# Synchronisation of the vector engine's last-layer stage (hidden2, y_sb) in the hand-scheduled DLRM tower

A Trainium2 kernel in raw Bass, reviewed for correctness before it was run.

## The reference

~~~python
import numpy as np
import jax
import jax.numpy as jnp
def _softmax(x, axis=-1):
    return jax.nn.softmax(x, axis=axis)
def _gelu(x):
    return jax.nn.gelu(x, approximate=True)
def _silu(x):
    return jax.nn.silu(x)
def _sigmoid(x):
    return jax.nn.sigmoid(x)
def _layernorm(x, axis=-1, eps=1e-05):
    m = jnp.mean(x, axis=axis, keepdims=True)
    v = jnp.var(x, axis=axis, keepdims=True)
    return (x - m) / jnp.sqrt(v + eps)
def _scatter_add(tgt, idx, src, axis=0):
    return tgt.at[idx].add(src)
def _segment_sum(src, seg, n):
    return jax.ops.segment_sum(src, seg, n)
kernel_name = 'mk_dlrm_tower_d1_rec_r8_b9d384'
def setup_inputs(seed: int=0):
    np.random.seed(seed)
    _w = jnp.asarray
    def _rec_inputs():
        import jax
        import jax.numpy as jnp
        _tk = jax.random.key(seed)
        dense_ctx = jax.random.normal(jax.random.fold_in(_tk, 190), (2048, 16), jnp.float32)
        ids = jnp.stack([jax.random.randint(jax.random.fold_in(_tk, 200 + f), (2048,), 0, v, jnp.int32) for f, v in enumerate([1250, 12500, 1000, 1250, 1000, 1000, 1000, 1250, 1000, 1000, 1250, 1250, 12500, 12500, 1000, 12500, 12500, 1250, 1000, 12500, 1250, 12500, 12500, 1250, 1000, 1250, 1000, 1000, 1250, 1000, 1000, 1250])], axis=1)
        tbl_0 = 0.05 * jax.random.normal(jax.random.fold_in(_tk, 500 + 0), (1250, 256), jnp.float32)
        tbl_1 = 0.05 * jax.random.normal(jax.random.fold_in(_tk, 500 + 1), (12500, 256), jnp.float32)
        tbl_2 = 0.05 * jax.random.normal(jax.random.fold_in(_tk, 500 + 2), (1000, 256), jnp.float32)
        tbl_3 = 0.05 * jax.random.normal(jax.random.fold_in(_tk, 500 + 3), (1250, 256), jnp.float32)
        tbl_4 = 0.05 * jax.random.normal(jax.random.fold_in(_tk, 500 + 4), (1000, 256), jnp.float32)
        tbl_5 = 0.05 * jax.random.normal(jax.random.fold_in(_tk, 500 + 5), (1000, 256), jnp.float32)
        tbl_6 = 0.05 * jax.random.normal(jax.random.fold_in(_tk, 500 + 6), (1000, 256), jnp.float32)
        tbl_7 = 0.05 * jax.random.normal(jax.random.fold_in(_tk, 500 + 7), (1250, 256), jnp.float32)
        tbl_8 = 0.05 * jax.random.normal(jax.random.fold_in(_tk, 500 + 8), (1000, 256), jnp.float32)
        tbl_9 = 0.05 * jax.random.normal(jax.random.fold_in(_tk, 500 + 9), (1000, 256), jnp.float32)
        tbl_10 = 0.05 * jax.random.normal(jax.random.fold_in(_tk, 500 + 10), (1250, 256), jnp.float32)
        tbl_11 = 0.05 * jax.random.normal(jax.random.fold_in(_tk, 500 + 11), (1250, 256), jnp.float32)
        tbl_12 = 0.05 * jax.random.normal(jax.random.fold_in(_tk, 500 + 12), (12500, 256), jnp.float32)
        tbl_13 = 0.05 * jax.random.normal(jax.random.fold_in(_tk, 500 + 13), (12500, 256), jnp.float32)
        tbl_14 = 0.05 * jax.random.normal(jax.random.fold_in(_tk, 500 + 14), (1000, 256), jnp.float32)
        tbl_15 = 0.05 * jax.random.normal(jax.random.fold_in(_tk, 500 + 15), (12500, 256), jnp.float32)
        tbl_16 = 0.05 * jax.random.normal(jax.random.fold_in(_tk, 500 + 16), (12500, 256), jnp.float32)
        tbl_17 = 0.05 * jax.random.normal(jax.random.fold_in(_tk, 500 + 17), (1250, 256), jnp.float32)
        tbl_18 = 0.05 * jax.random.normal(jax.random.fold_in(_tk, 500 + 18), (1000, 256), jnp.float32)
        tbl_19 = 0.05 * jax.random.normal(jax.random.fold_in(_tk, 500 + 19), (12500, 256), jnp.float32)
        tbl_20 = 0.05 * jax.random.normal(jax.random.fold_in(_tk, 500 + 20), (1250, 256), jnp.float32)
        tbl_21 = 0.05 * jax.random.normal(jax.random.fold_in(_tk, 500 + 21), (12500, 256), jnp.float32)
        tbl_22 = 0.05 * jax.random.normal(jax.random.fold_in(_tk, 500 + 22), (12500, 256), jnp.float32)
        tbl_23 = 0.05 * jax.random.normal(jax.random.fold_in(_tk, 500 + 23), (1250, 256), jnp.float32)
        tbl_24 = 0.05 * jax.random.normal(jax.random.fold_in(_tk, 500 + 24), (1000, 256), jnp.float32)
        tbl_25 = 0.05 * jax.random.normal(jax.random.fold_in(_tk, 500 + 25), (1250, 256), jnp.float32)
        tbl_26 = 0.05 * jax.random.normal(jax.random.fold_in(_tk, 500 + 26), (1000, 256), jnp.float32)
        tbl_27 = 0.05 * jax.random.normal(jax.random.fold_in(_tk, 500 + 27), (1000, 256), jnp.float32)
        tbl_28 = 0.05 * jax.random.normal(jax.random.fold_in(_tk, 500 + 28), (1250, 256), jnp.float32)
        tbl_29 = 0.05 * jax.random.normal(jax.random.fold_in(_tk, 500 + 29), (1000, 256), jnp.float32)
        tbl_30 = 0.05 * jax.random.normal(jax.random.fold_in(_tk, 500 + 30), (1000, 256), jnp.float32)
        tbl_31 = 0.05 * jax.random.normal(jax.random.fold_in(_tk, 500 + 31), (1250, 256), jnp.float32)
        _rk = jax.random.fold_in(_tk, 7)
        W_top1 = 0.0441942 * jax.random.normal(jax.random.fold_in(_tk, 801), (512, 512), jnp.float32)
        W_top2 = 0.0441942 * jax.random.normal(jax.random.fold_in(_tk, 802), (512, 256), jnp.float32)
        W_top3 = 0.0625 * jax.random.normal(jax.random.fold_in(_tk, 803), (256, 1), jnp.float32)
        b_top1 = jnp.zeros((512,), jnp.float32)
        b_top2 = jnp.zeros((256,), jnp.float32)
        return (dense_ctx, ids, tbl_0, tbl_1, tbl_2, tbl_3, tbl_4, tbl_5, tbl_6, tbl_7, tbl_8, tbl_9, tbl_10, tbl_11, tbl_12, tbl_13, tbl_14, tbl_15, tbl_16, tbl_17, tbl_18, tbl_19, tbl_20, tbl_21, tbl_22, tbl_23, tbl_24, tbl_25, tbl_26, tbl_27, tbl_28, tbl_29, tbl_30, tbl_31, W_top1, b_top1, W_top2, b_top2, W_top3)
    dense_ctx, ids, tbl_0, tbl_1, tbl_2, tbl_3, tbl_4, tbl_5, tbl_6, tbl_7, tbl_8, tbl_9, tbl_10, tbl_11, tbl_12, tbl_13, tbl_14, tbl_15, tbl_16, tbl_17, tbl_18, tbl_19, tbl_20, tbl_21, tbl_22, tbl_23, tbl_24, tbl_25, tbl_26, tbl_27, tbl_28, tbl_29, tbl_30, tbl_31, W_top1, b_top1, W_top2, b_top2, W_top3 = _rec_inputs()
    def _L0_rec_setup():
        import jax, jax.numpy as jnp
        import numpy as np
        B, N, D = (1024, 32, 256)
        key = jax.random.key(seed)
        x = jax.random.normal(key, (B, N, D), dtype=jnp.float32)
        return {'x': x}
    _L0_rec_all = _L0_rec_setup()
    _L0_rec_in = {k: v for k, v in _L0_rec_all.items() if k in ()}
    del _L0_rec_all
    return {'dense_ctx': dense_ctx, 'ids': ids, 'tbl_0': tbl_0, 'tbl_1': tbl_1, 'tbl_2': tbl_2, 'tbl_3': tbl_3, 'tbl_4': tbl_4, 'tbl_5': tbl_5, 'tbl_6': tbl_6, 'tbl_7': tbl_7, 'tbl_8': tbl_8, 'tbl_9': tbl_9, 'tbl_10': tbl_10, 'tbl_11': tbl_11, 'tbl_12': tbl_12, 'tbl_13': tbl_13, 'tbl_14': tbl_14, 'tbl_15': tbl_15, 'tbl_16': tbl_16, 'tbl_17': tbl_17, 'tbl_18': tbl_18, 'tbl_19': tbl_19, 'tbl_20': tbl_20, 'tbl_21': tbl_21, 'tbl_22': tbl_22, 'tbl_23': tbl_23, 'tbl_24': tbl_24, 'tbl_25': tbl_25, 'tbl_26': tbl_26, 'tbl_27': tbl_27, 'tbl_28': tbl_28, 'tbl_29': tbl_29, 'tbl_30': tbl_30, 'tbl_31': tbl_31, 'W_top1': W_top1, 'b_top1': b_top1, 'W_top2': W_top2, 'b_top2': b_top2, 'W_top3': W_top3}
def reference(dense_ctx, ids, tbl_0, tbl_1, tbl_2, tbl_3, tbl_4, tbl_5, tbl_6, tbl_7, tbl_8, tbl_9, tbl_10, tbl_11, tbl_12, tbl_13, tbl_14, tbl_15, tbl_16, tbl_17, tbl_18, tbl_19, tbl_20, tbl_21, tbl_22, tbl_23, tbl_24, tbl_25, tbl_26, tbl_27, tbl_28, tbl_29, tbl_30, tbl_31, W_top1, b_top1, W_top2, b_top2, W_top3):
    import jax
    import jax.numpy as jnp
    def _L0_rec_ref(x):
        import jax, jax.numpy as jnp
        import numpy as np
        B, N, D = (1024, 32, 256)
        b, n, d = x.shape
        iu, ju = jnp.triu_indices(n, k=1)
        dots = jnp.einsum('bnd,bmd->bnm', x, x)
        return dots[:, iu, ju]
    e = jnp.stack([tbl_0[ids[:, 0]], tbl_1[ids[:, 1]], tbl_2[ids[:, 2]], tbl_3[ids[:, 3]], tbl_4[ids[:, 4]], tbl_5[ids[:, 5]], tbl_6[ids[:, 6]], tbl_7[ids[:, 7]], tbl_8[ids[:, 8]], tbl_9[ids[:, 9]], tbl_10[ids[:, 10]], tbl_11[ids[:, 11]], tbl_12[ids[:, 12]], tbl_13[ids[:, 13]], tbl_14[ids[:, 14]], tbl_15[ids[:, 15]], tbl_16[ids[:, 16]], tbl_17[ids[:, 17]], tbl_18[ids[:, 18]], tbl_19[ids[:, 19]], tbl_20[ids[:, 20]], tbl_21[ids[:, 21]], tbl_22[ids[:, 22]], tbl_23[ids[:, 23]], tbl_24[ids[:, 24]], tbl_25[ids[:, 25]], tbl_26[ids[:, 26]], tbl_27[ids[:, 27]], tbl_28[ids[:, 28]], tbl_29[ids[:, 29]], tbl_30[ids[:, 30]], tbl_31[ids[:, 31]]], axis=1)
    z = _L0_rec_ref(e)
    z = z.reshape(z.shape[0], -1)
    h = jnp.concatenate([z, dense_ctx], axis=1)
    h = jnp.maximum(h @ W_top1 + b_top1, 0.0)
    h = jnp.maximum(h @ W_top2 + b_top2, 0.0)
    y = h @ W_top3
    return y
_drawn_inputs = setup_inputs
def setup_inputs(seed=0):
    import zlib
    import numpy as np
    out = dict(_drawn_inputs(seed))
    spreads = {'b_top1': (0.0, 0.1), 'b_top2': (0.0, 0.1)}
    factors = {}
    for name, (base, spread) in spreads.items():
        noise = np.random.default_rng([zlib.crc32(name.encode()), seed]).standard_normal(out[name].shape)
        drawn = base * np.exp(spread * noise) if base else spread * noise
        out[name] = jnp.asarray(drawn.astype(out[name].dtype))
    for name, factor in factors.items():
        out[name] = (out[name] * factor).astype(out[name].dtype)
    return out
~~~

## The kernel before

This version failed with a data race:

~~~text
RaceCondition: Single-core race (core 0)
WRITE(hidden2) without proper synchronization with prior op READ(hidden2) which is DVE instruction #1201, but this WRITE is only synchronized with DVE instructions through #1200.
Prior Instruction I-3086 : DVE TensorReduce wait:S[y_out]>=208 out=[dt.float32@y_sb0_set:[[1, 128], [1, 1]]] in=[dt.float32@hidden2_set:[[256, 128], [1, 256]]] op=AluOpType.add axis=AxisListType.X  update:S[y_done]++1
Current Instruction I-3088 : DVE TensorTensor wait:S[h2_done]>=16 out=[dt.float32@hidden2_set:[[256, 128], [1, 256]]] in=[dt.float32@bank_a_set:[[512, 128], [1, 256]], dt.float32@b2_sb_set:[[256, 128], [1, 256]]] op=AluOpType.add  update:S[h2_kept]++1
~~~

~~~python
from contextlib import ExitStack
import numpy as np
import concourse.bass as bass
import concourse.mybir as mybir
FIELDS = 32
D = 256
P = 128
BATCH = 2048
CONTEXT = 16
HALF = FIELDS // 2
PAIRS = FIELDS * (FIELDS - 1) // 2
CYCLIC = FIELDS * (HALF - 1)
HIDDEN1 = 512
HIDDEN2 = 256
SMALL_ROWS = 1000
SMALL_FIELDS = [2, 4, 5, 6]
SMALL = len(SMALL_FIELDS)
SLOTS = SMALL_FIELDS + [f for f in range(FIELDS) if f not in SMALL_FIELDS]
def pair_order():
    upper = np.zeros((FIELDS, FIELDS), np.int64)
    rows, cols = np.triu_indices(FIELDS, k=1)
    upper[rows, cols] = upper[cols, rows] = np.arange(PAIRS)
    upper = upper[np.ix_(SLOTS, SLOTS)]
    order = [upper[i, (i + k) % FIELDS] for i in range(FIELDS) for k in range(1, HALF)]
    order += [upper[i, i + HALF] for i in range(HALF)]
    order += list(range(PAIRS, PAIRS + CONTEXT))
    return np.array(order)
def dlrm_tower(nc, dense_ctx, ids, small_ids, tables, w1, b1, w2, b2, w3, out):
    fp32 = mybir.dt.float32
    fp32r = mybir.dt.float32r
    int32 = mybir.dt.int32
    ALU = mybir.AluOpType
    ACT = mybir.ActivationFunctionType
    TILES = BATCH // P
    CHUNKS = D // P
    TURNED = 4
    STEPS = FIELDS // TURNED
    LAST_DVE = 4
    LAST_DVE_0 = 2
    BLOCK = 32
    DB = P // BLOCK
    QUADS = P // FIELDS
    GROUPS = P // QUADS
    PORTIONS = 8
    GPP = GROUPS // PORTIONS
    FEATURES = PAIRS + CONTEXT
    COLS = FIELDS - 1
    KC = FEATURES // P
    M1 = HIDDEN1 // P
    ZROW = FIELDS + HALF
    SUB = 8
    SP = SMALL_ROWS // SUB
    AT_ONCE = SMALL // 2
    PAIR_OF = {3: 0, 4: 1, 5: 0, 6: 0, 7: 1}
    PICKS = 3
    LOADED = 5
    ctx = ExitStack()
    with ctx:
        def sbuf(name, shape, dt=fp32):
            return ctx.enter_context(nc.sbuf_tensor(name, shape, dt))
        def psum(name, shape):
            return ctx.enter_context(nc.psum_tensor(name, shape, fp32))
        def sem(name):
            return ctx.enter_context(nc.semaphore(name))
        row_ids = [sbuf(f"row_ids{i}", [P, FIELDS], int32) for i in range(2)]
        ids_across = sbuf("ids_across", [SP, AT_ONCE, 2 * P], int32)
        sub_row = sbuf("sub_row", [SP, SUB], int32)
        one_hot = sbuf("one_hot", [SP, SUB, AT_ONCE, 2 * P], fp32r)
        small = sbuf("small", [SP, SMALL, SUB, 2, D], fp32r)
        rows = sbuf("rows", [P, FIELDS - SMALL, D])
        turned = [sbuf(f"turned{i}", [P, CHUNKS, P, FIELDS]) for i in range(2)]
        ahead = sbuf("ahead", [P, CHUNKS, P, AT_ONCE])
        gram_sb = sbuf("gram_sb", [P, GROUPS, COLS])
        products = sbuf("products", [P, COLS * (ZROW + 1)])
        features = sbuf("features", [P, FEATURES])
        features_t = sbuf("features_t", [P, KC, P])
        hidden1 = sbuf("hidden1", [P, M1, P])
        hidden2 = sbuf("hidden2", [P, HIDDEN2])
        y_sb = [sbuf(f"y_sb{i}", [P, 1]) for i in range(2)]
        w1_sb = sbuf("w1_sb", [P, KC, HIDDEN1])
        w2_sb = sbuf("w2_sb", [P, M1, HIDDEN2])
        w3_sb = sbuf("w3_sb", [P, HIDDEN2])
        b1_sb = sbuf("b1_sb", [P, M1])
        b2_sb = sbuf("b2_sb", [P, HIDDEN2])
        ident = sbuf("ident", [P, P])
        work_ps = [psum(f"work_ps{i}", [P, 2, 512]) for i in range(2)]
        gram_banks = [psum(f"gram_ps{i}", [P, GPP * P]) for i in range(2)]
        bank_a = psum("bank_a", [P, KC * P])
        bank_b = psum("bank_b", [P, M1 * P])
        row_ids_in = [sem(f"row_ids_in{i}") for i in range(2)]
        ids_across_in = sem("ids_across_in")
        dense_in = sem("dense_in")
        weights_in = sem("weights_in")
        small_in = [sem(f"small_in{i}") for i in range(SMALL)]
        small_gathered = sem("small_gathered")
        gathered = {k: sem(f"gathered{k}") for k in range(1, STEPS)}
        ids_spent = sem("ids_spent")
        slots_open = sem("slots_open")
        ident_zero = sem("ident_zero")
        ident_ready = sem("ident_ready")
        sub_row_ready = sem("sub_row_ready")
        high_ready = sem("high_ready")
        low_ready = sem("low_ready")
        one_hot_made = sem("one_hot_made")
        produced = sem("produced")
        produced_kept = sem("produced_kept")
        ahead_placed = sem("ahead_placed")
        dve_turned = sem("dve_turned")
        step_turned = sem("step_turned")
        act_kept = sem("act_kept")
        gram_done = sem("gram_done")
        cut_out = sem("cut_out")
        unfolded = sem("unfolded")
        wrapped = sem("wrapped")
        picked = sem("picked")
        ft_done = sem("ft_done")
        ft_kept = sem("ft_kept")
        h1_done = sem("h1_done")
        h1_kept = sem("h1_kept")
        h2_done = sem("h2_done")
        h2_kept = sem("h2_kept")
        h2_weighed = sem("h2_weighed")
        y_done = sem("y_done")
        y_out = sem("y_out")
        gram_ps = [b[:, 0:GPP * QUADS * COLS].rearrange("p (g q j) -> p g q j", g=GPP, q=QUADS) for b in gram_banks]
        block = ctx.enter_context(nc.Block())
        small_raw = turned[1][0:SP, :, :, :].rearrange("p c s f -> p (c s f)").rearrange(
            "p (t r d) -> p t r d", t=SMALL, r=SUB)
        small_rows = products[:, 0:AT_ONCE * D].rearrange("p (f d) -> p f d", f=AT_ONCE)
        square = products[:, 0:COLS * ZROW].rearrange("p (i j) -> p i j", j=ZROW)
        diagonal = products[:, :].rearrange("p (i k) -> p i k", k=ZROW + 1)
        quads = [t[:, :, :, :].rearrange("d c (g q) f -> d c g (q f)", q=QUADS) for t in turned]
        columns = [t[:, :, :, 0:COLS].rearrange("d c (g q) f -> d c g q f", q=QUADS) for t in turned]
        blocks = [t[:, :, :, :].rearrange("d c (g q) f -> d f c q g", q=QUADS) for t in turned]
        kept = [t[:, :, :, :].rearrange("d c (g q) f -> d c q g f", q=QUADS) for t in turned]
        ahead_kept = ahead[:, :, :, :].rearrange("d c (g q) f -> d c q g f", q=QUADS)
        def looked_up(parity_n):
            return AT_ONCE * (1 - parity_n)
        def by_dve(t, k):
            if isinstance(t, int) and t == 0:
                return 1 + k
            return 1 + LAST_DVE_0 + (t - 1) * LAST_DVE + k
        def by_pe(t, k):
            if isinstance(t, int) and t == 0:
                return k - LAST_DVE_0
            return STEPS - 1 - LAST_DVE_0 + (t - 1) * (STEPS - 1 - LAST_DVE) + k - LAST_DVE
        @block.sync
        def _(sp):
            def load_row_ids(t, par):
                sp.dma_start(row_ids[par][:, :], ids[bass.ds(t * P, P), :]).then_inc(row_ids_in[par], 16)
            def load_ids_across(n, parity):
                at = looked_up(parity)
                sp.dma_start(ids_across[:, :, :],
                             small_ids[at:at + AT_ONCE, bass.ds(n * P, 2 * P)].partition_broadcast(SP),
                             ).then_inc(ids_across_in, 16)
            def load_dense(t):
                sp.dma_start(features[:, PAIRS:FEATURES],
                             dense_ctx[bass.ds(t * P, P), :]).then_inc(dense_in, 16)
            def store_y(t, par):
                sp.wait_ge(y_done, t + 1)
                sp.dma_start(out[bass.ds(t * P, P), :], y_sb[par][:, :]).then_inc(y_out, 16)
            def during(t, par):
                if not (isinstance(t, int) and t == TILES - 1):
                    last_dve = LAST_DVE_0 if isinstance(t, int) and t == 1 else LAST_DVE
                    sp.wait_ge(dve_turned, by_dve(t - 1, last_dve))
                    sp.sem_inc(ids_spent, 1)
                    sp.wait_ge(step_turned, by_pe(t - 1, STEPS - 1))
                    load_row_ids(t + 1, 1 - par)
                if not (isinstance(t, int) and t >= TILES - 2):
                    sp.wait_ge(one_hot_made, t + 2)
                    load_ids_across(t + 2, par)
                if not (isinstance(t, int) and t < 2):
                    store_y(t - 2, par)
                sp.wait_ge(ft_done, t)
                load_dense(t)
            load_row_ids(0, 0)
            load_ids_across(0, 0)
            for i in (2, 3, 0, 1):
                sp.dma_start(small_raw[:, i, :, :], tables[i].rearrange("(p r) d -> p r d", r=SUB),
                             ).then_inc(small_in[i], 16)
            load_row_ids(1, 1)
            load_dense(0)
            sp.dma_start(w1_sb[:, :, :], w1.rearrange("(k p) n -> p k n", p=P)).then_inc(weights_in, 16)
            sp.dma_start(w2_sb[:, :, :], w2.rearrange("(k p) n -> p k n", p=P)).then_inc(weights_in, 16)
            sp.dma_start(w3_sb[:, :], w3.rearrange("n a -> (a n)").partition_broadcast(P)).then_inc(weights_in, 16)
            sp.dma_start(b1_sb[:, :], b1).then_inc(weights_in, 16)
            sp.dma_start(b2_sb[:, :], b2.partition_broadcast(P)).then_inc(weights_in, 16)
            for n in (1, 2):
                sp.wait_ge(one_hot_made, n)
                load_ids_across(n, n % 2)
            during(1, 1)
            with sp.Fori(1, TILES // 2 - 1) as u:
                for par in range(2):
                    during(u * 2 + par, par)
            for t in range(TILES - 2, TILES):
                during(t, t % 2)
            for t in range(TILES - 2, TILES):
                store_y(t, t % 2)
            sp.wait_ge(y_out, 16 * TILES)
        @block.gpsimd
        def _(pool):
            def fetch(table, par, into, done):
                pool.indirect_dma_start(
                    out=into, out_offset=None, in_=tables[table],
                    in_offset=bass.IndirectOffsetOnAxis(ap=row_ids[par][:, table:table + 1], axis=0),
                ).then_inc(done, 16)
            def gather(u, par, first):
                t = u * 2 + par
                pool.wait_ge(row_ids_in[par], (u + 1) * 16)
                pool.sem_inc(slots_open, 1)
                if first:
                    for f in range(AT_ONCE):
                        fetch(f, par, small_rows[:, f, :], small_gathered)
                for k in range(1, STEPS):
                    if not first:
                        if k <= (LAST_DVE_0 if isinstance(t, int) and t == 1 else LAST_DVE):
                            pool.wait_ge(dve_turned, by_dve(t - 1, k))
                        else:
                            pool.wait_ge(step_turned, by_pe(t - 1, k))
                        pool.sem_inc(slots_open, 1)
                    for f in range(k * TURNED, (k + 1) * TURNED):
                        fetch(f, par, rows[:, f - SMALL, :], gathered[k])
            pool.memset(ident[:, :], 0.0).then_inc(ident_zero, 1)
            pool.wait_ge(ident_zero, 1)
            pool.affine_select(out=ident[:, :], in_=ident[:, :], compare_op=ALU.not_equal, fill=1.0,
                               base=0, pattern=[[-1, P]], channel_multiplier=1).then_inc(ident_ready, 1)
            pool.iota(sub_row[:, :], pattern=[[1, SUB]], base=0, channel_multiplier=SUB).then_inc(sub_row_ready, 1)
            gather(0, 0, True)
            gather(0, 1, False)
            with pool.Fori(1, TILES // 2) as u:
                for par in range(2):
                    gather(u, par, False)
        @block.tensor
        def _(pe):
            def turn(t, k):
                pe.wait_ge(gathered[k], (t + 1) * 16 * TURNED)
                if k == 7:
                    if not (isinstance(t, int) and t == TILES - 1):
                        pe.wait_ge(produced_kept, (t + 2) * AT_ONCE)
                elif k == 4:
                    pe.wait_ge(produced_kept, AT_ONCE)
                elif k == 6:
                    pe.wait_ge(act_kept, by_pe(t, 5))
                elif k == 5 and isinstance(t, int) and t == 0:
                    pe.wait_ge(act_kept, by_pe(t, 3))
                elif k == 5:
                    pe.wait_ge(act_kept, by_pe(t - 1, 6))
                for c in range(CHUNKS):
                    for j in range(TURNED):
                        last = pe.transpose(work_ps[PAIR_OF[k]][:, c, j * P:(j + 1) * P],
                                            rows[:, k * TURNED + j - SMALL, c * P:(c + 1) * P], ident[:, :])
                last.then_inc(step_turned, 1)
            def look_up(n, parity):
                pe.wait_ge(one_hot_made, n + 1)
                if isinstance(n, int) and n <= 1:
                    pe.wait_ge(low_ready, (n + 1) * AT_ONCE)
                if isinstance(n, int) and n == 1:
                    pe.wait_ge(act_kept, by_pe(0, 4))
                elif not (isinstance(n, int) and n == 0):
                    pe.wait_ge(act_kept, by_pe(n - 2, STEPS - 1))
                for f in range(AT_ONCE):
                    for c in range(CHUNKS):
                        for r in range(SUB):
                            for part in range(2):
                                last = pe.matmul(work_ps[1][:, f, c * 2 * P:(c + 1) * 2 * P],
                                                 small[:, looked_up(parity) + f, r, part, c * P:(c + 1) * P],
                                                 one_hot[:, r, f, :], start=(r == 0 and part == 0),
                                                 stop=(r == SUB - 1 and part == 1))
                    last.then_inc(produced, 1)
            def gram(t, par, portion):
                if portion == 0:
                    pe.wait_ge(act_kept, by_pe(t, STEPS - 1))
                    pe.wait_ge(dve_turned, by_dve(t, LAST_DVE_0 if isinstance(t, int) and t == 0 else LAST_DVE))
                if not (isinstance(t, int) and t == 0 and portion < 2):
                    pe.wait_ge(cut_out, t * PORTIONS + portion - 1)
                for g in range(GPP):
                    for c in range(CHUNKS):
                        group = portion * GPP + g
                        last = pe.matmul(gram_ps[portion % 2][:, g, :, :], quads[par][:, c, group, :],
                                         columns[par][:, c, group, :, :],
                                         start=(c == 0), stop=(c == CHUNKS - 1))
                last.then_inc(gram_done, 1)
            def turn_features(t):
                pe.wait_ge(picked, (t + 1) * PICKS)
                pe.wait_ge(dense_in, (t + 1) * 16)
                if not (isinstance(t, int) and t == 0):
                    pe.wait_ge(h2_kept, t)
                for c in range(KC):
                    last = pe.transpose(bank_a[:, c * P:(c + 1) * P],
                                        features[:, c * P:(c + 1) * P], ident[:, :])
                last.then_inc(ft_done, 1)
            def layer1(t):
                pe.wait_ge(ft_kept, t + 1)
                for m in range(M1):
                    for c in range(KC):
                        last = pe.matmul(bank_b[:, m * P:(m + 1) * P], w1_sb[:, c, m * P:(m + 1) * P],
                                         features_t[:, c, :], start=(c == 0), stop=(c == KC - 1))
                last.then_inc(h1_done, 1)
            def layer2(t):
                for c in range(M1):
                    pe.wait_ge(h1_kept, t * M1 + c + 1)
                    last = pe.matmul(bank_a[:, 0:HIDDEN2], hidden1[:, c, :], w2_sb[:, c, :],
                                     start=(c == 0), stop=(c == M1 - 1))
                last.then_inc(h2_done, 1)
            def tile(t, par):
                for portion in range(PORTIONS):
                    gram(t - 1, 1 - par, portion)
                look_up(t + 1, 1 - par)
                turn(t, 5)
                turn_features(t - 1)
                layer1(t - 1)
                turn(t, 6)
                turn(t, 7)
                layer2(t - 1)
            look_up(0, 0)
            pe.wait_ge(ident_ready, 1)
            turn(0, 3)
            turn(0, 4)
            turn(0, 5)
            look_up(1, 1)
            turn(0, 6)
            turn(0, 7)
            pe.wait_ge(weights_in, 16 * LOADED)
            tile(1, 1)
            with pe.Fori(1, TILES // 2 - 1) as u:
                for par in range(2):
                    tile(u * 2 + par, par)
            tile(TILES - 2, 0)
            for portion in range(PORTIONS):
                gram(TILES - 2, 0, portion)
            turn(TILES - 1, 5)
            turn_features(TILES - 2)
            layer1(TILES - 2)
            turn(TILES - 1, 6)
            turn(TILES - 1, 7)
            for portion in range(PORTIONS):
                gram(TILES - 1, 1, portion)
            layer2(TILES - 2)
            turn_features(TILES - 1)
            layer1(TILES - 1)
            layer2(TILES - 1)
        @block.scalar
        def _(act):
            def keep_turned(t, par, k):
                act.wait_ge(step_turned, by_pe(t, k))
                for c in range(CHUNKS):
                    last = act.activation(
                        kept[par][:, c, :, :, k * TURNED:(k + 1) * TURNED],
                        work_ps[PAIR_OF[k]][:, c, :].rearrange("p (f q g) -> p q g f", f=TURNED, q=QUADS), ACT.Copy)
                last.then_inc(act_kept, 1)
            def place_ahead(n, parity):
                act.wait_ge(produced_kept, n * AT_ONCE)
                at = looked_up(1 - parity)
                act.activation(turned[parity][:, :, :, at:at + AT_ONCE], ahead[:, :, :, :],
                               ACT.Copy).then_inc(ahead_placed, 1)
            def keep_produced(n, parity):
                for f in range(AT_ONCE):
                    act.wait_ge(produced, n * AT_ONCE + f + 1)
                    if not (isinstance(n, int) and n == 0):
                        act.wait_ge(ahead_placed, n)
                    field = work_ps[1][:, f, :].rearrange("p (c t q g) -> p c t q g", c=CHUNKS, t=2, q=QUADS)
                    act.activation(kept[parity][:, :, :, :, looked_up(parity) + f], field[:, :, 0, :, :], ACT.Copy)
                    act.activation(ahead_kept[:, :, :, :, f], field[:, :, 1, :, :],
                                   ACT.Copy).then_inc(produced_kept, 1)
            def cut(t, portion):
                act.wait_ge(gram_done, t * PORTIONS + portion + 1)
                if portion == 0 and not (isinstance(t, int) and t == 0):
                    act.wait_ge(unfolded, t)
                for q in range(QUADS):
                    at = slice(q * FIELDS, (q + 1) * FIELDS)
                    last = act.activation(gram_sb[at, portion * GPP:(portion + 1) * GPP, :],
                                          gram_ps[portion % 2][at, :, q, :], ACT.Copy)
                last.then_inc(cut_out, 1)
            def pick(t):
                act.wait_ge(unfolded, t + 1)
                act.activation(square[:, FIELDS - HALF + 1:COLS, FIELDS:ZROW],
                               square[:, FIELDS - HALF + 1:COLS, 0:HALF], ACT.Copy).then_inc(wrapped, 1)
                act.wait_ge(wrapped, t + 1)
                if not (isinstance(t, int) and t == 0):
                    act.wait_ge(ft_done, t)
                cyclic = features[:, 0:CYCLIC].rearrange("p (i k) -> p i k", i=FIELDS)
                act.activation(cyclic[:, 0:COLS, :], diagonal[:, 0:COLS, 1:HALF], ACT.Copy).then_inc(picked, 1)
                act.activation(cyclic[:, COLS, :], square[:, 0:HALF - 1, COLS], ACT.Copy).then_inc(picked, 1)
                act.activation(features[:, CYCLIC:PAIRS], diagonal[:, 0:HALF, HALF],
                               ACT.Copy).then_inc(picked, 1)
            def keep_features(t):
                act.wait_ge(ft_done, t + 1)
                act.activation(features_t[:, :, :], bank_a[:, :].rearrange("p (k s) -> p k s", k=KC),
                               ACT.Copy).then_inc(ft_kept, 1)
            def keep_hidden1(t):
                act.wait_ge(h1_done, t + 1)
                for m in range(M1):
                    act.activation(hidden1[:, m, :], bank_b[:, m * P:(m + 1) * P], ACT.Relu,
                                   bias=b1_sb[:, m:m + 1]).then_inc(h1_kept, 1)
            def tile(t, par):
                for portion in range(PORTIONS):
                    cut(t - 1, portion)
                place_ahead(t + 1, 1 - par)
                pick(t - 1)
                keep_produced(t + 1, 1 - par)
                keep_turned(t, par, 5)
                keep_features(t - 1)
                keep_hidden1(t - 1)
                keep_turned(t, par, 6)
                keep_turned(t, par, 7)
            for i in (2, 3, 0, 1):
                act.wait_ge(small_in[i], 16)
                act.activation(small[:, i, :, 0, :], small_raw[:, i, :, :], ACT.Copy).then_inc(high_ready, 1)
            keep_produced(0, 0)
            keep_turned(0, 0, 3)
            keep_turned(0, 0, 4)
            act.wait_ge(low_ready, SMALL)
            place_ahead(1, 1)
            keep_turned(0, 0, 5)
            keep_produced(1, 1)
            keep_turned(0, 0, 6)
            keep_turned(0, 0, 7)
            act.wait_ge(weights_in, 16 * LOADED)
            tile(1, 1)
            with act.Fori(1, TILES // 2 - 1) as u:
                for par in range(2):
                    tile(u * 2 + par, par)
            tile(TILES - 2, 0)
            for portion in range(PORTIONS):
                cut(TILES - 2, portion)
            pick(TILES - 2)
            keep_turned(TILES - 1, 1, 5)
            keep_features(TILES - 2)
            keep_hidden1(TILES - 2)
            keep_turned(TILES - 1, 1, 6)
            keep_turned(TILES - 1, 1, 7)
            for portion in range(PORTIONS):
                cut(TILES - 1, portion)
            pick(TILES - 1)
            keep_features(TILES - 1)
            keep_hidden1(TILES - 1)
        @block.vector
        def _(dve):
            def turn_blocks(par, slots, of_rows):
                for q in range(QUADS):
                    of_quad = of_rows[q * BLOCK:(q + 1) * BLOCK, :, :].rearrange(
                        "s f (c r d) -> s f c r d", c=CHUNKS, r=DB)
                    for r in range(DB):
                        last = dve.transpose(blocks[par][r * BLOCK:(r + 1) * BLOCK, slots, :, q, :],
                                             of_quad[:, :, :, r, :])
                last.then_inc(dve_turned, 1)
            def turn(t, par, k):
                dve.wait_ge(gathered[k], (t + 1) * 16 * TURNED)
                if k == 1 and not (isinstance(t, int) and t < 2):
                    dve.wait_ge(gram_done, (t - 1) * PORTIONS)
                turn_blocks(par, slice(k * TURNED, (k + 1) * TURNED),
                            rows[:, k * TURNED - SMALL:(k + 1) * TURNED - SMALL, :])
            def unfold(t):
                dve.wait_ge(cut_out, (t + 1) * PORTIONS)
                if not (isinstance(t, int) and t == 0):
                    dve.wait_ge(picked, t * PICKS)
                dve.transpose(square[:, 0:COLS, 0:FIELDS],
                              gram_sb[:, :, :].rearrange("p g j -> p j g")).then_inc(unfolded, 1)
            def make_one_hot(n):
                dve.wait_ge(ids_across_in, (n + 1) * 16)
                if not (isinstance(n, int) and n == 0):
                    dve.wait_ge(produced, n * AT_ONCE)
                for r in range(SUB):
                    last = dve.tensor_scalar(one_hot[:, r, :, :].rearrange("p f s -> p (f s)"),
                                             ids_across[:, :, :].rearrange("p f s -> p (f s)"),
                                             sub_row[:, r:r + 1], None, ALU.is_equal)
                last.then_inc(one_hot_made, 1)
            def last_layers(t, par):
                dve.wait_ge(h2_done, t + 1)
                dve.tensor_tensor(hidden2[:, :], bank_a[:, 0:HIDDEN2], b2_sb[:, :], ALU.add).then_inc(h2_kept, 1)
                dve.wait_ge(h2_kept, t + 1)
                dve.scalar_tensor_tensor(out=hidden2[:, :], in0=hidden2[:, :], scalar=0.0, in1=w3_sb[:, :],
                                         op0=ALU.max, op1=ALU.mult).then_inc(h2_weighed, 1)
                dve.wait_ge(h2_weighed, t + 1)
                if not (isinstance(t, int) and t < 2):
                    dve.wait_ge(y_out, (t - 1) * 16)
                dve.reduce_sum(y_sb[par][:, :], hidden2[:, :], axis=mybir.AxisListType.X).then_inc(y_done, 1)
            def tile(t, par, makes):
                for k in range(1, LAST_DVE):
                    turn(t, par, k)
                unfold(t - 1)
                turn(t, par, LAST_DVE)
                if makes:
                    make_one_hot(t + 2)
                if not (isinstance(t, int) and t >= TILES - 2):
                    last_layers(t - 1, 1 - par)
            def make_low(i, nth):
                dve.wait_ge(high_ready, nth)
                dve.tensor_tensor(small[:, i, :, 1, :], small_raw[:, i, :, :], small[:, i, :, 0, :],
                                  ALU.subtract).then_inc(low_ready, 1)
            dve.wait_ge(sub_row_ready, 1)
            make_one_hot(0)
            dve.wait_ge(small_gathered, 16 * AT_ONCE)
            turn_blocks(0, slice(0, AT_ONCE), small_rows)
            make_low(2, 1)
            make_low(3, 2)
            turn(0, 0, 1)
            make_low(0, 3)
            make_low(1, 4)
            make_one_hot(1)
            turn(0, 0, 2)
            make_one_hot(2)
            dve.wait_ge(low_ready, SMALL)
            dve.wait_ge(weights_in, 16 * LOADED)
            tile(1, 1, True)
            with dve.Fori(1, TILES // 2 - 1) as u:
                for par in range(2):
                    tile(u * 2 + par, par, True)
            tile(TILES - 2, 0, False)
            turn(TILES - 1, 1, 1)
            turn(TILES - 1, 1, 2)
            last_layers(TILES - 3, 1)
            turn(TILES - 1, 1, 3)
            unfold(TILES - 2)
            turn(TILES - 1, 1, 4)
            unfold(TILES - 1)
            last_layers(TILES - 2, 0)
            last_layers(TILES - 1, 1)
def kernel(**inputs):
    import concourse.bacc as bacc
    from concourse.bass_utils import run_bass_kernel_spmd
    nc = bacc.Bacc("TRN2", target_bir_lowering=False, num_devices=1)
    laid = {name: np.ascontiguousarray(a) for name, a in inputs.items()}
    laid["W_top1"] = np.ascontiguousarray(laid["W_top1"][pair_order()])
    laid["ids"] = np.ascontiguousarray(laid["ids"][:, SLOTS])
    small_ids = laid["ids"][:, :SMALL].T
    laid["small_ids"] = np.ascontiguousarray(np.concatenate([small_ids, small_ids[:, :P]], axis=1))
    laid["b_top1"] = np.ascontiguousarray(laid["b_top1"].reshape(-1, P).T)
    arrays, aps = {}, {}
    for name, a in laid.items():
        arrays[f"in_{name}"] = a
        aps[name] = nc.dram_tensor(f"in_{name}", a.shape, mybir.dt.from_np(a.dtype), kind="ExternalInput").ap()
    out = nc.dram_tensor("out_y", (BATCH, 1), mybir.dt.float32, kind="ExternalOutput").ap()
    dlrm_tower(nc, aps["dense_ctx"], aps["ids"], aps["small_ids"], [aps[f"tbl_{f}"] for f in SLOTS],
               aps["W_top1"], aps["b_top1"], aps["W_top2"], aps["b_top2"], aps["W_top3"], out)
    r = run_bass_kernel_spmd(nc, [arrays], core_ids=[0])
    return r.results[0]["out_y"]
~~~

## The change

The last stage adds the second bias, applies ReLU, weights by W_top3 and row-sums into a per-tile output, all through one `hidden2` buffer. The change makes each tile's first write to `hidden2` wait until the previous tile's row sum has finished, using the `y_done` count that the sum already raises. Tile 0 has no predecessor and skips the wait. The rest of the schedule is kept.

~~~diff
--- before.py
+++ after.py
@@ -466,8 +466,10 @@
                                              sub_row[:, r:r + 1], None, ALU.is_equal)
                 last.then_inc(one_hot_made, 1)
             def last_layers(t, par):
                 dve.wait_ge(h2_done, t + 1)
+                if not (isinstance(t, int) and t == 0):
+                    dve.wait_ge(y_done, t)
                 dve.tensor_tensor(hidden2[:, :], bank_a[:, 0:HIDDEN2], b2_sb[:, :], ALU.add).then_inc(h2_kept, 1)
                 dve.wait_ge(h2_kept, t + 1)
                 dve.scalar_tensor_tensor(out=hidden2[:, :], in0=hidden2[:, :], scalar=0.0, in1=w3_sb[:, :],
                                          op0=ALU.max, op1=ALU.mult).then_inc(h2_weighed, 1)
~~~

## The check

The check is the build for the chip, then a run in the instruction-level simulator with its race detector on. The run must end, and the outputs must be finite and agree with the reference within bounds. The ways it can end:

A. it passes
B. a data race: two accesses to the same memory (SBUF, PSUM or DRAM) that nothing orders, a PSUM bank conflict among them
C. a semaphore race: a wait that different increments can meet, or an increment or clear that is not ordered with a wait and can change what the wait sees
D. deadlock or hang: instructions wait on each other for ever, whether the build finds the cycle, the simulator stops, or the run times out
E. NaN or inf turns up in an output or on the way
F. wrong values: finite, but they differ from the reference by more than the check allows
G. a read of memory that was never written or still holds another tile's data, or an access out of bounds
H. the build refuses the kernel: no space, an operand or instruction that the hardware rules do not allow, or a check of the builder such as low-precision accumulation
I. the chip stops the program with an error

## The review, before the run

**The reported race, `hidden2`.** The writers are the `tensor_tensor` and the in-place `scalar_tensor_tensor`; the last reader is `reduce_sum`.
- The reported pair has `y_out>=208`, which is (14-1)*16, so the reader is tile 14. `h2_done>=16` is tile 15. These are the two back-to-back calls at the tail.
- In earlier tiles, `unfold(t)` follows the previous reduce in vector order. It feeds `pick`, `turn_features`, `layer1`, `layer2` and then `h2_done`, so the next write was already ordered.
- At the tail, `unfold(TILES - 1)` precedes both calls, so only the `h2_weighed` wait covered tile 14. That matches "through #1200".
- `dve.wait_ge(y_done, t)` with t=15 needs 15 increments. The fifteenth is on the tile-14 reduce itself, so the write is now ordered.

**Deadlock from the new wait.** `y_done` is raised once per call, and calls run 0, 1..12 (loop), 13, 14, 15. At call t the earlier calls give exactly t, and nothing later is needed. The loop passes a symbolic t-1 starting at 1. The first call is integer 0 and skips the wait. Two waits before one instruction already occur with `h2_weighed` and `y_out`.

**`y_sb` and `y_out`.** `reduce_sum` for t waits for `(t - 1) * 16`, which covers stores 0..t-2, including the last store from that parity's buffer. This is the place that deserves the least trust. Stores t-2 and t-1 share `y_out` with no wait on it between them, and the Trainium skill's DMA page warns that partial completions of two DMAs can fill one count.
- The tail's wait for 224 has the same ordering relation as every earlier trip, and the failing run passed those.
- Store 13 is issued before `turn(15,3)`, both remaining unfolds and last_layers(14). Store 14 needs y_done 15, so the two are far apart in time.
- The final wait, 256, is the full total.

**What was not yet exercised.** The failing instruction had already met `h2_done>=16`, so tensor work for all tiles was finished. Only tile 15's three vector operations and the last stores remained. The values had not been compared, so the arithmetic needs tracing.

**Layout.**
- Both transpose paths put sample q*32+g at storage position (g, q). `cut` then leaves `gram_sb[q*32+i, g, j]`, and the block transpose gives `square[s, j, i]`.
- `diagonal[i,k]` is offset 49i+k, which equals `square[i, i+k]`. The maximum used is 30+15=45, below 48. Rows 17..30 have columns 32..47 filled by the wrap copy.
- Field 31 reads `square[0:15, 31]`, and the opposite pairs read i+16 up to 31. The count is 480+16+16=512, matching `pair_order` and the permuted W_top1.

**Small tables.** Even n looks up slots 2 and 3, odd n slots 0 and 1, each for tiles n and n+1. `place_ahead` uses the opposite parity's slots. Tile 0 gets slots 0 and 1 from the gather. Ids for n=15 end at 2176, the padded width. One-hot rows are 8p+r, matching `(p r)`. The high and low parts sum to the fp32 value, so precision loss should be small.

**MLP.** b1 is laid out [128,4] to match the per-partition bias. Layer 2 gives [sample,256], so the broadcast b2 and w3 are correct. ReLU precedes the W_top3 product.

**PSUM.** Eight banks are used: 4 work, 2 gram, bank_a and bank_b. Gram uses 496 of 512 columns. Accumulation groups in a bank run one after another, so the bank-wide start rule in the skill's PSUM page is respected. `bank_a` is reused only after `h2_kept`, and `layer2` writes it only after `h1_kept`, which follows `keep_features`.

**Turned buffers.** Turned slots are rewritten after `gram_done`. `turn(15,7)` is covered by `turn(15,6)`'s wait on `act_kept`.

**Uninitialised reads.** None found; unused `products` columns are never picked.

Chances: A 90%, B 3%, C 2%, D 1%, E 0.5%, F 2%, G 0.5%, H 0.5%, I 0.5%.

Forecast: A

## The result

The version passed the check.

## Why

The added wait supplies the edge that the failing run lacked.

**What was missing.** `hidden2` is a single buffer, read last in each call by `reduce_sum` and written first in the next by `tensor_tensor`. The race report gives the tiles through their waits. `y_out>=208` is `(t - 1) * 16` with t=14, and `h2_done>=16` is `t + 1` with t=15. These are the last two calls of the vector program, back to back.

The earlier calls did not race because an `unfold` stands between each pair. `unfold(t)` comes after the previous reduce in vector order. Its `unfolded` count leads through `pick`, `turn_features`, `layer1` and `layer2` to the `h2_done` that the next call waits for.

At the tail, `unfold(TILES - 1)` comes before `last_layers(TILES - 2, 0)`. So tile 15's `h2_done` says nothing about tile 14's reduce. The latest vector work known complete was tile 14's `scalar_tensor_tensor`, through `h2_weighed`. That is one instruction short, as "through #1200" against "#1201" says.

**Why the new wait closes it.** `dve.wait_ge(y_done, t)` at t=15 asks for 15. Only `reduce_sum` raises `y_done`, once per call, and the calls run 0, 1 to 12 in the loop, 13, 14, 15. The fifteenth increment is tile 14's reduce itself. Before and after differ in this guarded wait alone; the first raced on `hidden2` and the second passed.

**Why it cannot hang.** At call t, exactly t earlier calls stand before it in vector order. Tile 14's reduce waits for `h2_weighed` at 15 and `y_out` at 208, and stores 0 to 12 need `y_done` up to 13. Nothing waits on a later call.

**Slips that would break it (not run).**
- `dve.wait_ge(y_done, t + 1)` would wait for the reduce further down in the same call. The vector engine would stop on its first call if the wait were unguarded, and on the next call with the guard.
- Waiting for `h2_weighed` at t would cover the multiply but not the reduce. The same pair would stay unordered.
- Relying on vector program order alone is the earlier version. It failed.

**The neighbours.** `bank_a` is rewritten by `turn_features` only after `pe.wait_ge(h2_kept, t)`. For t=15 that means tile 14's read of the bank is done. `y_sb[1]` is rewritten for tile 15 after `y_out` reaches 224, the full total of stores 0 to 13.

**Values.** The earlier version stopped before its outputs were compared, so it says nothing about the arithmetic. This pass does: the outputs were finite and within bounds. That supports the pair order, the permuted `W_top1`, the high and low split of the small tables and the layer layouts together.

**Not settled.** The runs do not show whether the detector examines two stores in flight on the shared `y_out`. Nor do they show how close the outputs came to the bounds, or what the wait costs in time.

## On a chip

The Trainium skill's page "DMA: Bandwidth & Descriptors" says that two DMAs in flight on one semaphore can together reach a count before the earlier one has finished. By the code, stores 13 and 14 share `y_out` with no wait on it between them. No chip run is shown.

## The review in hindsight

The forecast was right. The deciding step was turning the two waits in the report into tiles 14 and 15, then asking why earlier tiles had not raced. The order of `unfold(TILES - 1)` before both last calls answered that. It also showed that a wait on the fifteenth `y_done` is exactly the missing edge. Counting one increment per call then ruled out a hang.

One sentence claims more than the code gives: "Store 13 is issued before `turn(15,3)`, both remaining unfolds and last_layers(14)." `store_y(13)` waits for the reduce of tile 13, which precedes `turn(TILES - 1, 1, 3)` in vector order. Nothing makes the sync engine issue the store before that turn starts. What the code does put between stores 13 and 14 is the sync engine's wait for `ft_done` at 15, `load_dense(15)`, then the wait for `y_done` at 15. The conclusion "far apart in time" is therefore a timing estimate, as its wording half admits. It did not affect the outcome. Naming `y_out` as the place of least trust was sound.

## What to carry to other kernels

When a buffer is safe in a steady loop only because other work stands between its uses, check the prologue and the drained tail separately, where that work can move ahead of both uses. For a single buffer with no drain between its uses, check that the next first write waits on a count raised by the last reader itself or by a later compute instruction of the reader's engine, directly or through a chain of waits as with `unfold` in the loop, on each engine that reads the buffer, since a count from an earlier step of the same chain stops short of that read. Same-engine program order did not satisfy the race detector here. Where the wait is on the engine's own count, as here, count the increments up to it and check that it asks for no instruction that comes after it.
